# A change to a kernel

A Trainium2 kernel in raw Bass. Each change is traced through the code before it is run; then its result is given, and at the end why.

## The inputs

From the reference program:

~~~python
kernel_name = 'mk_decoder_preln_d1_seqx_r4_e7ee21'
~~~

The reference program's inputs, by name, type and shape:

~~~text
x: float32 [4, 1024, 256]
ctx_1024: float32 [4, 77, 256]
mask_BxSxS2_ik0: int32 [4, 1024, 77]
L0_attn_qkv_w: float32 [768, 256]
L0_attn_qkv_b: float32 [768]
L0_attn_out_w: float32 [256, 256]
L0_attn_out_b: float32 [256]
L0_xattn_Wq: float32 [256, 256]
L0_xattn_bq: float32 [256]
L0_xattn_Wk: float32 [256, 256]
L0_xattn_bk: float32 [256]
L0_xattn_Wv: float32 [256, 256]
L0_xattn_bv: float32 [256]
L0_xattn_Wo: float32 [256, 256]
L0_xattn_bo: float32 [256]
L0_ffn_index_b: int32 [512]
L0_ffn_index_t: int32 [512]
L0_ffn_sw1: float32 [128, 256]
L0_ffn_sb1: float32 [128]
L0_ffn_sw2: float32 [128, 256]
L0_ffn_sb2: float32 [128]
L0_ffn_sw3: float32 [256, 128]
L0_ffn_sb3: float32 [256]
L0_ffn_s_ln_g: float32 [128]
L0_ffn_s_ln_b: float32 [128]
L0_ffn_sg_w: float32 [1, 256]
L0_ffn_sg_b: float32 [1]
L0_ffn_eg_w: float32 [8, 256]
L0_ffn_eg_b: float32 [8]
L0_ffn_exp_bias: float32 [8]
L0_ffn_ew1: float32 [8, 128, 256]
L0_ffn_eb1: float32 [8, 128]
L0_ffn_ew2: float32 [8, 128, 256]
L0_ffn_eb2: float32 [8, 128]
L0_ffn_ew3: float32 [8, 256, 128]
L0_ffn_eb3: float32 [8, 256]
L0_ffn_sel_ln_g: float32 [128]
L0_ffn_sel_ln_b: float32 [128]
~~~

## The kernel

This version passes the check below. Parts that the changes do not touch are left out, as marked.

~~~python
from collections import namedtuple
from contextlib import ExitStack
import concourse.bass as bass
from concourse import mybir
F32 = mybir.dt.float32
BF16 = mybir.dt.bfloat16
I32 = mybir.dt.int32
U32 = mybir.dt.uint32
ALU = mybir.AluOpType
ACT = mybir.ActivationFunctionType
P = 128
NB, S, D = 4, 1024, 256
TPB = S // P
NT = NB * TPB
CH = D // P
NH, HD = 16, 16
HC = NH // CH
HV = HD + 1
# ... lines 19 to 28 left out
GT = 4
NG = NT // GT
GW = GT * P
AHEAD = 8
# ... lines 33 to 36 left out
LAST = NG + NMG - 1
def wait(eng, sem, value):
    if value > 0:
        eng.wait_ge(sem, value)
def decoder_block(nc, A):
    ctx = ExitStack()
    with ctx:
# ... lines 44 to 60 left out
        w_out = sb("w_out", [P, CH, D])
# ... lines 62 to 109 left out
        vp = sb("vp", [P, 3, NH // 2, 96])
        k_tok = sb("k_tok", [P, 2, D])
        state = sb("state", [P, 3, CH, 2, HD])
        den = sb("den", [P, NH])
        rden = sb("rden", [P, 2, NH])
        rdx = sb("rdx", [P, D])
        rden_t = sb("rden_t", [P, 2, D])
        s_t = sb("s_t", [P, RG, 4, P])
        attn_t = sb("attn_t", [P, 2, CH, P])
        h2 = sb("h2", [P, 2, D])
        h2t = sb("h2t", [P, 2, CH, P])
# ... lines 121 to 213 left out
        bank = [ctx.enter_context(nc.psum_tensor(f"bank{i}", [P, 512], F32)) for i in range(4)]
# ... lines 215 to 217 left out
        x_in = [sem(f"x_in{g}") for g in range(NG)]
        mask_in = [sem(f"mask_in{g}") for g in range(2)]
        rows_stored = [sem(f"rows_stored{g}") for g in range(NG)]
        out_stored = sem("out_stored")
        (t1_done, qk_done, v_done, s_done, ktr_done, st_done, t2_done, sc_done, num_done, den_done, ptr_done,
         rdt_done, out_done, px_done, prep_pe, t3_done, x1_done, x12_done, ztr_done, y_done) = (
            sem(f"pe_{n}") for n in ("t1", "qk", "v", "s", "ktr", "st", "t2", "xscore", "num", "den", "ptr",
                                     "rdt", "out", "px", "prep", "t3", "x1", "x12", "ztr", "y"))
        (s_copied, h1_ready, h1t_ready, ktok_ready, qpar_ready, h2t_ready, exp_done, pt_ready, rdx_ready,
         rdt_ready, prep_act, h3_ready, h3t_ready, hx_ready, th_ready) = (
            sem(f"act_{n}") for n in ("s", "h1", "h1t", "ktok", "qpar", "h2t", "exp", "pt", "rdx", "rdt",
                                      "prep", "h3", "h3t", "hx", "th"))
        (x1_ready, x2_ready, stat_done, mv_ready, s_masked, qk_ready, qkc_ready, ksum_ready, state_ready,
         v_ready, max_done, nmx_ready, attn_ready, den_ready, rden_ready, rsum_done, xmask_ready, prep_dve,
         init_dve, first_stat, mv_first_ready, u_ready, z_ready, zstat_done, zmv_ready, out_ready) = (
            sem(f"dve_{n}") for n in ("x1", "x2", "stat", "mv", "s_masked", "qk", "qkc", "ksum", "state",
                                      "v", "max", "nmx", "attn", "den", "rden", "rsum", "xmask", "prep",
# ... lines 235 to 272 left out
        def is_tile(t):
            return 0 <= t < NT
        def is_group(n):
            return 0 <= n < NG
        def is_moe(n):
            return NG <= n <= LAST
# ... lines 279 to 283 left out
        def _(sp):
# ... lines 285 to 307 left out
            for g in range(3, NG):
                load(x[:, g * GT:(g + 1) * GT, :], x_v[g], x_in[g])
            sp.wait_ge(x1_ready, 1)
# ... lines 311 to 320 left out
            load(hs_v, zeros[:, :].unsqueeze(1).to_broadcast([P, NBLK, D]), zeroed)
# ... lines 322 to 333 left out
            for g in range(5, NG):
# ... lines 335 to 339 left out
            sp.wait_ge(out_stored, 16 * NG)
            sp.wait_ge(scattered, 16 * MT)
        @block.tensor
        def _(pe):
# ... lines 344 to 350 left out
            def qk_block(g, blk, dst):
                wait(pe, h1t_ready, GT * (g + 1))
                cb = BLOCKS[blk]
                for ch in range(CH):
                    mm = pe.matmul(dst[:, :], w_qkv[:, ch, cb * P:(cb + 1) * P], h1t[:, g % 3, ch, :],
                                   start=(ch == 0), stop=(ch == CH - 1))
                mm.then_inc(qk_done, 1)
            def values(t):
                wait(pe, h1t_ready, t + 1)
                for ch in range(CH):
                    mm = pe.matmul(bank[0][:, 0:D], h1t[:, (t // GT) % 3, ch, tok(t)], w_qkv[:, ch, 2 * D:3 * D],
                                   start=(ch == 0), stop=(ch == CH - 1))
                mm.then_inc(v_done, 1)
            def scores(t):
                slot = (t // GT) % 2
                wait(pe, qk_ready, 4 * (t // GT) + 2)
                wait(pe, qpar_ready, 4 * (t // GT + 1))
                wait(pe, s_masked, 2 * t)
                wait(pe, s_copied, 2 * t)
                for ch in range(CH):
                    for par in range(2):
                        for r in range(RG):
                            rows = slice(32 * r, 32 * r + 32)
                            col = (2 * ch + par) * P
                            mm = pe.matmul(sbank[r][:, col:col + P], kt(slot, ch)[rows, tok(t)],
                                           qpar(slot, ch, par)[rows, tok(t)], start=True, stop=True)
                mm.then_inc(s_done, 1)
            def from_state(t):
                slot = (t // GT) % 2
                wait(pe, h1t_ready, min(t + 1 + AHEAD + 1, NT))
                wait(pe, x2_ready, t - 2)
                wait(pe, state_ready, 2 * updates(t - 1) + 2)
                for ch in range(CH):
                    for r in range(RG):
                        rows = slice(32 * r, 32 * r + 32)
                        pe.matmul(bank[3][rows, ch * P:(ch + 1) * P],
                                  state[rows, (t - 1) % 3, ch, :, :].rearrange("p s e -> p (s e)"),
                                  qall(slot, ch)[rows, tok(t)], start=(ch == 0), stop=False, skip_group_check=True)
            def numerators(t):
                wait(pe, h1t_ready, min(t + 1 + AHEAD + 1, NT))
                wait(pe, x2_ready, t - 2)
                first = starts(t)
                wait(pe, s_masked, 2 * t + 2)
                wait(pe, s_pooled, 2 * t + 2)
                wait(pe, v_ready, t + 1)
                for ch in range(CH):
                    for par in range(2):
                        for r in range(RG):
                            head = HC * ch + 2 * r + par
                            v_of = vp[:, t % 3, head // 2, 32 * par:32 * par + 32]
                            mm = pe.matmul(bank[3][32 * r:32 * r + 32, ch * P:(ch + 1) * P], v_of,
                                           s_t[:, r, 2 * ch + par, :], start=(first and ch + par == 0),
                                           stop=(ch + par == 2), skip_group_check=True)
                mm.then_inc(num_done, 1)
            def step(pe, i):
                K, M, B, F, V = i, i - 1, i - 3, i + AHEAD, i + 1
                g = i // GT + 1
                if is_tile(M):
                    scores(M)
                if is_tile(B):
                    wait(pe, h2_ready, B + 1)
                    wait(pe, pt_ready, B)
                    for ch in range(CH):
                        mm = transpose(bank[1][:, ch * P:(ch + 1) * P], h2[:, B % 2, ch * P:(ch + 1) * P])
                    mm.then_inc(t2_done, 1)
# ... lines 416 to 424 stand in the diff
                        wait(pe, h2t_ready, B + 1)
                    for ch in range(CH):
                        mm = transpose(bank[1][:, ch * P:(ch + 1) * P], kt((K // GT) % 2, ch)[:, tok(K)])
                    mm.then_inc(ktr_done, 1)
                if is_tile(K):
                    wait(pe, qkc_ready, 2 * (K // GT) + 2)
                    wait(pe, rdt_ready, K)
                    for ch in range(CH):
                        mm = pe.matmul(bank[2][:, ch * HC:(ch + 1) * HC], qkc((K // GT) % 2, ch)[:, tok(K)], head8[:, :],
                                       start=(ch == 0), stop=(ch == CH - 1), skip_group_check=True)
                    mm.then_inc(den_done, 1)
# ... lines 436 to 442 stand in the diff
                    wait(pe, ktok_ready, K + 1)
                    wait(pe, den_ready, K + 1)
                    wait(pe, v_ready, K + 1)
                    for ch in range(CH):
                        for r in range(RG):
                            col = D + ch * 2 * HD
                            v_of = vp[:, K % 3, RG * ch + r, :].rearrange("p (s e) -> p s e", s=2)[:, :, 0:HD]
                            mm = pe.matmul(bank[2][32 * r:32 * r + 32, col:col + 2 * HD],
                                           k_tok[:, K % 2, ch * P + 32 * r:ch * P + 32 * r + 32], v_of,
                                           start=True, stop=True, skip_group_check=True)
                    mm.then_inc(st_done, 1)
                if is_tile(B):
                    if is_tile(K):
                        wait(pe, ktok_ready, K + 1)
                    wait(pe, h2t_ready, B + 1)
                    off = (B // TPB) * KX
                    for ch in range(CH):
# ... lines 460 to 465 stand in the diff
                    to_features(pe, i - NT)
                    gate_products(pe, i - NT - 1)
# ... lines 468 to 487 stand in the diff
                        wait(pe, attn_ready, M + 1)
                    pe.matmul(bank[3][:, 0:D], prob_t[:, B % 2, :], w_value[0:KX, B // TPB, :], start=True, stop=True)\
                        .then_inc(px_done, 1)
                if i == NT:
                    expert_bias(pe)
                    expert_means(pe, 0)
                elif i == NT + 1:
                    expert_means(pe, 1)
                    expert_means(pe, 2)
                elif i == NT + 2:
                    expert_means(pe, 3)
                if i >= NT:
                    y_products(pe, i - NT - 2)
            def prep(pe):
                pe.wait_ge(w_x_in, 16 * 7)
                pe.wait_ge(qk_ready, 4)
                for n, (w, out) in enumerate(((w_xk, 0), (w_xv, 2))):
                    for fo in range(CH):
                        for ec in range(CH):
                            mm = pe.matmul(sbank[out + fo][:, 0:NB * KX], w[:, ec, fo * P:(fo + 1) * P],
                                           ctx_t[:, ec, :], start=(ec == 0), stop=(ec == CH - 1))
                        mm.then_inc(prep_pe, 1)
                for eo in range(CH):
                    pe.wait_ge(prep_act, 2)
                    for fc in range(CH):
                        mm = pe.matmul(sbank[eo][:, 0:NB * KX], w_xq[:, fc, eo * P:(eo + 1) * P],
                                       xk_t[:, fc, :], start=(fc == 0), stop=(fc == CH - 1))
                    mm.then_inc(prep_pe, 1)
                pe.wait_ge(prep_act, 4)
                pe.wait_ge(prep_dve, 1)
                for fc in range(CH):
                    mm = pe.matmul(sbank[2][:, 0:NB * KX], bq_wide[:, fc, :], xk_t[:, fc, :],
                                   start=(fc == 0), stop=(fc == CH - 1))
                mm.then_inc(prep_pe, 1)
                for pr in range(2):
                    if pr:
                        pe.wait_ge(prep_act, 5)
                    for i in range(2):
                        bt = 2 * pr + i
                        for fc in range(CH):
                            mm = pe.matmul(sbank[3 - 3 * pr][0:KX, i * D:(i + 1) * D], xv_t[:, fc, bt * KX:(bt + 1) * KX],
                                           w_xo[:, fc, :], start=(fc == 0), stop=(fc == CH - 1))
                    mm.then_inc(prep_pe, 1)
                pe.wait_ge(prep_act, 6)
                pe.wait_ge(prep_dve, 3)
# ... lines 533 to 535 left out
            def to_features(pe, n):
# ... lines 537 to 546 left out
                elif is_moe(n):
                    wait(pe, h3t_ready, 2 * n)
                    pe.wait_ge(hs_loaded[n - NG], 16)
                    for ch in range(CH):
                        for j, b in enumerate(blocks_of(n - NG)):
                            mm = transpose(sbank[ch][:, j * P:(j + 1) * P], hs_in[:, b, ch * P:(ch + 1) * P])
                    mm.then_inc(t3_done, 1)
            def gate_products(pe, n, expert=None):
                if is_group(n):
# ... lines 556 to 558 left out
                    for blk in range(2):
                        for ch in range(CH):
                            mm = pe.matmul(sbank[2 + blk][:, :], w_12[:, ch, blk * HF:(blk + 1) * HF], h3t[:, n % 2, ch, :],
                                           start=(ch == 0), stop=(ch == CH - 1))
                        mm.then_inc((x1_done, x12_done)[blk], 1)
                elif is_moe(n):
                    k = n - NG
                    wait(pe, h3t_ready, 2 * (n + 1))
                    wait(pe, th_ready, NG)
                    wait(pe, z_ready, NG)
                    wait(pe, mz_ready, 2 * k)
                    for j, b in enumerate(blocks_of(k)):
# ... lines 571 to 574 left out
                        mm = pe.matmul(dst, block_hot[:, b:b + 1].to_broadcast([NE, P]), be_12[:, :], start=False, stop=True)
# ... lines 576 to 578 left out
            def z_features(pe, n):
                if is_moe(n):
                    k = n - NG
# ... lines 582 to 587 left out
            def y_products(pe, n, expert=None):
                if is_group(n):
                    wait(pe, x1_ready, NT)
# ... lines 591 to 603 left out
                elif is_moe(n):
                    k = n - NG
# ... lines 606 to 642 left out
            def route_ranks(pe):
# ... lines 644 to 647 left out
                for m in range(MT - 1):
                    later = onehot16[:, m:m + 1, :].to_broadcast([P, MT - 1 - m, NE])
# ... lines 650 to 672 left out
            for blk in range(4):
                qk_block(0, blk, sbank[blk])
            values(0)
# ... lines 676 to 693 left out
                    route_features(pe, 1)
                y_products(pe, q - 1)
            route_logits(pe)
            for q in (5, 6):
                to_features(pe, q + 1)
                gate_products(pe, q)
                y_products(pe, q - 1)
                if q == 5:
                    route_ranks(pe)
            onehot_features(pe)
            pe.wait_ge(block_ready, 1)
            expert = [pe.value_load(block_i[0:1, b:b + 1], min_val=0, max_val=NE - 1) for b in range(NBLK)]
            for q in range(7, LAST + 2):
                z_features(pe, q - 1)
                to_features(pe, q + 1)
                gate_products(pe, q, expert)
                y_products(pe, q - 1, expert)
                if q in (8, 9):
                    gathered_bias(pe, q - 8)
        @block.scalar
        def _(act):
            def copy(dst, src):
                return act.activation(dst, src, ACT.Copy)
            def flat(t):
                return t.rearrange("p c n -> p (c n)")
            def norm_h1(t, mean_rstd, rstd):
                wait(act, t1_done, t - 1)
                act.activation(h1[:, t % 2, :], x[:, t, :], ACT.Identity, bias=mean_rstd, scale=rstd)\
                    .then_inc(h1_ready, 1)
            def evict_h1(t, src):
                wait(act, t1_done, t + 1)
                copy(h1t[:, (t // GT) % 3, :, tok(t)], src[:, 0:D].rearrange("p (c n) -> p c n", c=CH))\
                    .then_inc(h1t_ready, 1)
            def parities(g, ch):
                for par in range(2):
                    wait(act, qk_ready, 4 * g + 3 + ch)
                    wait(act, s_done, GT * (g - 1))
                    act.activation(qpar(g % 2, ch, par), qall(g % 2, ch), ACT.Identity, scale=parity[:, par:par + 1])\
                        .then_inc(qpar_ready, 1)
            def step(act, i):
                K, M, B, F = i, i - 1, i - 3, i + AHEAD
                g, blk = i // GT + 1, i % GT
                if is_tile(F):
                    if i == 0:
                        act.wait_ge(first_chain, 12)
                        norm_h1(F, nr_first[:, AHEAD:AHEAD + 1], r_first[:, AHEAD:AHEAD + 1])
                    else:
                        wait(act, nr_ready, i)
                        norm_h1(F, nr[:, i - 1, 0:1], rr[:, i - 1, 0:1])
                if is_tile(M):
                    for r in range(2):
                        wait(act, s_done, M + 1)
                        wait(act, num_done, M)
                        copy(flat(s_t[:, r, :, :]), sbank[r][:, :]).then_inc(s_copied, 1)
                if is_tile(B):
                    wait(act, t2_done, B + 1)
                    wait(act, sc_done, B - 1)
                    copy(flat(h2t[:, B % 2]), bank[1][:, 0:D]).then_inc(h2t_ready, 1)
                if i == NT:
                    norm_h3(0)
                if i >= NT:
                    evict_features(i - NT)
                if is_tile(F):
                    evict_h1(F, bank[3])
                if is_tile(K):
# ... lines 759 to 766 stand in the diff
                    wait(act, rsum_done, B - 1)
                    act.activation(prob[:, B % 2, :], sc[:, B % 2, :], ACT.Exp, bias=nmx[:, B % 2:B % 2 + 1], scale=XSCALE,
                                   accum_out=psum_[:, B % 2:B % 2 + 1]).then_inc(exp_done, 1)
                    wait(act, ptr_done, B + 1)
                    wait(act, px_done, B - 1)
                    copy(prob_t[:, B % 2, :], bank[1][0:KX, 0:P]).then_inc(pt_ready, 1)
                if is_tile(K):
                    wait(act, rden_ready, K + 1)
                    wait(act, rdt_done, K)
                    copy(rdx[:, :].rearrange("p (h e) -> p h e", e=HD),
                         rden[:, K % 2, :].unsqueeze(2).to_broadcast([P, NH, HD])).then_inc(rdx_ready, 1)
# ... lines 778 to 783 stand in the diff
            def prep(act):
                act.wait_ge(w_x_in, 16 * 7)
                for n, (dst, i) in enumerate(((xk_t, 1), (xv_t, 2))):
                    for fo in range(CH):
                        act.wait_ge(prep_pe, 2 * n + fo + 1)
                        act.activation(dst[:, fo, :], sbank[2 * n + fo][:, 0:NB * KX], ACT.Identity,
                                       bias=b_xqkv[:, i, fo:fo + 1]).then_inc(prep_act, 1)
                for eo in range(CH):
                    act.wait_ge(prep_pe, 5 + eo)
                    copy(w_score[:, eo, :], sbank[eo][:, 0:NB * KX]).then_inc(prep_act, 1)
                act.wait_ge(prep_pe, 7)
                copy(c_score[:, :], sbank[2][:, 0:NB * KX]).then_inc(prep_act, 1)
            def norm_h3(G):
                if not is_group(G):
                    return
                for j in range(2):
                    t = GT * G + j
                    s = t + 4
                    wait(act, nr_ready, s + 1)
                    wait(act, t3_done, G)
                    wait(act, x2_ready, t + 1)
                    act.activation(h3[:, j, :], x[:, t, :], ACT.Identity, bias=nr[:, s, 2:3], scale=rr[:, s, 2:3])\
                        .then_inc(h3_ready, 1)
            def evict_features(n):
                if is_group(n) or is_moe(n):
                    size = P * (GT if is_group(n) else len(blocks_of(n - NG)))
                    for ch in range(CH):
                        wait(act, t3_done, n + 1)
                        wait(act, x12_done, n - 1)
                        copy(h3t[:, n % 2, ch, 0:size], sbank[ch][:, 0:size]).then_inc(h3t_ready, 1)
            def gates(n):
                if is_group(n):
                    wait(act, x1_done, n + 1)
                    wait(act, u_ready, n)
                    act.activation(hx, sbank[2][:, :], ACT.Identity, bias=hb_1[:, 0:1], scale=0.5).then_inc(hx_ready, 1)
                    wait(act, z_ready, n)
                    act.wait_ge(hx_ready, n + 1)
                    act.activation(th, hx, ACT.Tanh).then_inc(th_ready, 1)
                elif is_moe(n):
                    k = n - NG
                    for half in range(2):
                        size = min(2, len(blocks_of(k)) - 2 * half)
                        if half == 0:
                            act.wait_ge(mxa_done, k + 1)
                        else:
                            act.wait_ge(x12_done, n + 1)
# ... lines 830 to 833 left out
            def evict_z(n):
                if is_moe(n):
                    k = n - NG
# ... lines 837 to 839 left out
                    copy(z_t[:, n % 2, 0:size], bank[0][:, 0:size]).then_inc(mzt_ready, 1)
            def evict_routed(half):
                act.wait_ge(hgt_pe, half + 1)
                copy(hgt[:, 2 * half:2 * half + 2, :, :].rearrange("p m c n -> p (m c n)"), bank[3][:, :])\
# ... lines 844 to 849 left out
            act.dma_start(w_out[:, :, :], A["w_out"].rearrange("(c p) n -> p c n", p=P)).then_inc(w_attn_in, 16)
# ... lines 851 to 860 left out
            parities(0, 0)
            parities(0, 1)
# ... lines 863 to 865 left out
            for q in range(3, LAST + 2):
# ... lines 867 to 877 left out
                if q == 7:
                    act.wait_ge(oht_pe, 1)
                    copy(flat(onehot_t), bank[3][0:NE, 0:MT * P]).then_inc(oht_ready, 1)
# ... lines 881 to 883 left out
        def _(dve):
            def heads(t):
                return t.rearrange("p (a s e) -> p a s e", s=2, e=HD)
            def qk_evict(n, src):
                g, blk = n // 4, n % 4
                wait(dve, qk_done, n + 1)
                wait(dve, s_done, GT * (g - 1))
                wait(dve, num_done, GT * (g - 2))
                cb = BLOCKS[blk]
                dst = kt(g % 2, blk) if blk < 2 else qall(g % 2, blk - 2)
                dve.tensor_scalar(dst, src[:, :], b_qk[:, cb:cb + 1], EPS, ALU.add, ALU.max).then_inc(qk_ready, 1)
            def v_evict(t):
                wait(dve, v_done, t + 1)
                wait(dve, num_done, t - 2)
                v_of = vp[:, t % 3].rearrange("p a (s e) -> p a s e", s=2)[:, :, :, 0:HD]
                dve.tensor_tensor(v_of, heads(bank[0][:, 0:D]), heads(b_v[:, :]), ALU.add).then_inc(v_ready, 1)
            def sum_keys(g, ch):
                wait(dve, qk_ready, 4 * g + ch + 1)
                wait(dve, ksum_ready, 2 * g + ch - 1)
                wait(dve, qkc_ready, 2 * g - 2)
                before = 0.0 if g % 2 == 0 else ksum((g - 1) % 2, ch)[:, GW - 1:GW]
                dve.tensor_tensor_scan(ksum(g % 2, ch), kt(g % 2, ch), zero1[:, 0:1].to_broadcast([P, GW]), before,
                                       ALU.add, ALU.add).then_inc(ksum_ready, 1)
            def by_queries(g, ch):
                wait(dve, qk_ready, 4 * g + 3 + ch)
                wait(dve, ksum_ready, 2 * g + ch + 1)
                wait(dve, den_done, GT * (g - 1))
                dve.tensor_tensor(qkc(g % 2, ch), ksum(g % 2, ch), qall(g % 2, ch), ALU.mult).then_inc(qkc_ready, 1)
            def new_state(t):
# ... lines 913 to 916 left out
                added = bank[2][:, D:D + CH * 2 * HD].rearrange("p (c s e) -> p c s e", c=CH, s=2)
# ... lines 918 to 922 left out
                    else:
                        dve.scalar_tensor_tensor(out=now, in0=added[:, :, par, :], scalar=own,
                                                 in1=state[:, (t - 1) % 3, :, par, :], op0=ALU.mult, op1=ALU.add)\
                            .then_inc(state_ready, 1)
            def step(dve, i):
                K, M, X1, B, X2, V, L = i, i - 1, i - 2, i - 3, i - 4, i + 1, i + AHEAD + 1
                g = i // GT + 1
                if is_tile(X1):
                    wait(dve, out_done, X1 + 1)
                    wait(dve, x_biased, X1 + 1)
                    dve.tensor_tensor(x[:, X1, :], bank[0][:, 0:D], x[:, X1, :], ALU.add).then_inc(x1_ready, 1)
                norms = []
                if is_tile(L):
                    norms.append((0, L))
                if is_tile(X1):
                    norms.append((1, X1))
                if is_tile(X2):
                    norms.append((2, X2))
                    wait(dve, px_done, X2 + 1)
                    wait(dve, rsum_done, X2 + 1)
                    dve.scalar_tensor_tensor(out=x[:, X2, :], in0=bank[3][:, 0:D], scalar=rsum[:, X2 % 2:X2 % 2 + 1],
                                             in1=x[:, X2, :], op0=ALU.mult, op1=ALU.add).then_inc(x2_ready, 1)
                if is_tile(M):
                    for r in range(2, RG):
                        wait(dve, s_done, M + 1)
                        wait(dve, num_done, M)
                        dve.tensor_tensor(s_t[:, r, :, :], sbank[r][:, :].rearrange("p (s q) -> p s q", s=4),
                                          causal[:, :].unsqueeze(1).to_broadcast([P, 4, P]), ALU.mult)\
                            .then_inc(s_masked, 1)
                for k, t in norms:
                    if k == 0:
                        wait(dve, x_in[t // GT], 16)
                    elif k == 1:
                        wait(dve, x1_ready, t + 1)
                    else:
                        wait(dve, x2_ready, t + 1)
                    wait(dve, mv_ready, i)
                    last = dve.bn_stats(stats[:, k, :], x[:, t, :])
                if norms:
                    last.then_inc(stat_done, 1)
                    wait(dve, stat_done, i + 1)
                    for k, t in norms:
                        last = dve.bn_aggr(mv[:, i, k, :], stats[:, k, :])
                    last.then_inc(mv_ready, 1)
                if i % GT == GT - 1 and i // GT < NG:
                    G = i // GT
# ... lines 969 to 976 stand in the diff
                    dve.tensor_scalar(den[:, :], bank[2][:, 0:NH], EPS, None, ALU.max).then_inc(den_ready, 1)
                if is_tile(V):
                    v_evict(V)
                if is_tile(K):
                    wait(dve, den_ready, K + 1)
                    wait(dve, rdx_ready, K - 1)
                    dve.reciprocal(rden[:, K % 2, :], den[:, :]).then_inc(rden_ready, 1)
                if is_tile(B):
                    dve.wait_ge(init_pool, 1)
                    dve.wait_ge(sc_done, B + 1)
                    wait(dve, exp_done, B - 1)
                    dve.wait_ge(xbias_ready, B // GT + 1)
                    dve.tensor_tensor_reduce(sc[:, B % 2, :], bank[1][:, 0:KX], xbias[:, (B // GT) % 2, B % GT, :], 1.0, -LOW,
                                             ALU.add, ALU.max, mx[:, B % 2:B % 2 + 1]).then_inc(max_done, 1)
                if is_tile(K) and (K + 1) % TPB:
                    new_state(K)
                if is_tile(B):
# ... lines 994 to 999 stand in the diff
                    wait(dve, out_done, M - 1)
                    dve.tensor_tensor(attn_t[:, M % 2, :, :].rearrange("p c n -> p (c n)"), bank[3][:, 0:D],
                                      rden_t[:, M % 2, :], ALU.mult).then_inc(attn_ready, 1)
                if is_tile(B):
                    wait(dve, exp_done, B + 1)
                    dve.reciprocal(rsum[:, B % 2:B % 2 + 1], psum_[:, B % 2:B % 2 + 1]).then_inc(rsum_done, 1)
                if i >= NT:
                    if i == NT:
                        expert_constants()
                        expert_bias()
                        expert_weights(0)
                    elif i == NT + 1:
                        expert_weights(1)
                        expert_weights(2)
                    elif i == NT + 2:
                        expert_weights(3)
                    at(i - NT - 1)
                if g < NG:
                    if i % GT in (1, 2):
                        sum_keys(g, i % GT - 1)
                    if i % GT == 3:
                        for ch in range(CH):
                            by_queries(g, ch)
            def prep(dve):
                dve.wait_ge(w_x_in, 16 * 7)
                dve.tensor_copy(bq_wide[:, :, :], b_xqkv[:, 0, :].unsqueeze(2).to_broadcast([P, CH, P]))\
                    .then_inc(prep_dve, 1)
                dve.wait_ge(w_ffn_in, 16 * 7)
                dve.tensor_copy(lnb_wide[:, :], ln_b[:, 0:1].to_broadcast([P, P])).then_inc(prep_dve, 1)
                dve.tensor_scalar(hb_1[:, :], b_12[:, 0:1], 0.5, None, ALU.mult)
                dve.tensor_scalar(w_3c[:, :], w_3[:, :], ln_g[:, 0:1], None, ALU.mult).then_inc(prep_dve, 1)
                for pr in range(2):
                    dve.wait_ge(prep_pe, 8 + pr)
                    for i in range(2):
                        last = dve.tensor_tensor(w_value[:, 2 * pr + i, :], sbank[3 - 3 * pr][0:KX, i * D:(i + 1) * D],
                                                 b_xo[:, :], ALU.add)
                    last.then_inc(prep_dve, 1)
                dve.wait_ge(prep_pe, 10)
                dve.tensor_tensor(y_bias[:, :], sbank[1][:, 0:D], b_3[:, :], ALU.add)
                dve.tensor_tensor(w_3c[:, :], w_3c[:, :], sbank[1][:, D:2 * D], ALU.subtract).then_inc(prep_dve, 1)
            def y_evict(n):
                if is_group(n):
                    for j in range(GT):
                        t = GT * n + j
                        wait(dve, y_done, t + 2 - t % 2)
                        wait(dve, zr_ready, n + 1)
                        wait(dve, x2_biased, n + 1)
                        dve.scalar_tensor_tensor(out=x[:, t, :], in0=bank[1 + j // 2][:, (j % 2) * D:(j % 2 + 1) * D],
                                                 scalar=z_r[:, n % 2, j:j + 1], in1=x[:, t, :], op0=ALU.mult, op1=ALU.add)\
                            .then_inc(out_ready, 1)
                elif is_moe(n):
                    k = n - NG
                    for j, b in enumerate(blocks_of(k)):
                        wait(dve, y_done, min(NT + b + 2 - b % 2, NT + NBLK))
                        wait(dve, mr_ready, k + 1)
                        dve.tensor_scalar(ys[:, b, :], bank[1 + j // 2][:, (j % 2) * D:(j % 2 + 1) * D],
                                          m_r[:, k, j:j + 1], None, ALU.mult).then_inc(ys_ready, 1)
            def gated(n):
                if is_group(n):
                    wait(dve, th_ready, n + 1)
                    dve.scalar_tensor_tensor(out=hx, in0=th, scalar=1.0, in1=hx, op0=ALU.add, op1=ALU.mult)\
                        .then_inc(u_ready, 1)
                    wait(dve, x12_done, n + 1)
                    wait(dve, u_ready, n + 1)
                    wait(dve, y_done, GT * (n - 1))
                    dve.scalar_tensor_tensor(out=z_t[:, n % 2, :], in0=sbank[3][:, :], scalar=b_12[:, 1:2], in1=hx,
                                             op0=ALU.add, op1=ALU.mult).then_inc(z_ready, 1)
                elif is_moe(n):
                    k = n - NG
                    for half in range(2):
                        size = min(2, len(blocks_of(k)) - 2 * half)
                        x12 = sbank[2 + half][:, :].rearrange("p (b s n) -> p b s n", b=2, s=2)
# ... lines 1072 to 1103 left out
            def expert_constants():
# ... lines 1105 to 1107 left out
                dve.tensor_copy(lnb_cols[:, :, :].rearrange("p a b -> p (a b)")[:, 0:NE * NE:NE + 1],
                                ln_b[:, 1:2].to_broadcast([P, NE])).then_inc(cols_ready, 1)
                dve.tensor_scalar(g_wide[:, :], ln_g[:, 1:2].to_broadcast([P, P]), 1.0 / HF, None, ALU.mult)\
                    .then_inc(cols_ready, 1)
                dve.tensor_copy(causal16[:, :], causal[:, :]).then_inc(cols_ready, 1)
                dve.tensor_tensor_scan(iota12[:, :], zero1[:, 0:1].to_broadcast([P, 12]),
                                       one1[:, 0:1].to_broadcast([P, 12]), -1.0, ALU.add, ALU.add).then_inc(cols_ready, 1)
# ... lines 1115 to 1133 left out
            def add_gate_bias():
                dve.wait_ge(logit_pe, 1)
                logits = bank[3][:, 0:MT * 16].rearrange("p (m n) -> p m n", m=MT)[:, :, 0:NE + 1]
                dve.tensor_tensor(logit[:, :, :], logits, b_gate[:, :].unsqueeze(1).to_broadcast([P, MT, NE + 1]),
# ... lines 1138 to 1143 left out
            def choose_experts():
# ... lines 1145 to 1147 left out
                then_wait(dve.tensor_tensor(pick[:, :, :], score[:, :, 0:NE],
                                            b_pick[:, :].unsqueeze(1).to_broadcast([P, MT, NE]), ALU.add))
# ... lines 1150 to 1156 left out
                then_wait(dve.tensor_tensor(onehot[:, :, :], iota8[:, :].unsqueeze(1).to_broadcast([P, MT, NE]),
                                            best_f[:, :].unsqueeze(2).to_broadcast([P, MT, NE]), ALU.is_equal))
                dve.tensor_copy(onehot16[:, :, :], onehot[:, :, :]).then_inc(onehot_ready, 1)
            def choose_slots():
# ... lines 1161 to 1163 left out
                then_wait(dve.tensor_tensor(over[:, :, :], total.unsqueeze(2).to_broadcast([P, NE, MT]),
                                            iota128[:, :].unsqueeze(1).to_broadcast([P, NE, MT]), ALU.is_gt))
                then_wait(dve.tensor_reduce(blocks[:, :], over[:, :, :], mybir.AxisListType.X, ALU.add))
                then_wait(dve.tensor_tensor_scan(end_block[:, :], blocks[:, :], zero1[:, 0:1].to_broadcast([P, NE]), 0.0,
# ... lines 1168 to 1170 left out
                place_ins = dve.tensor_tensor(place[:, :, :], ranks, base[:, :].unsqueeze(1).to_broadcast([P, MT, NE]),
# ... lines 1172 to 1178 left out
                then_wait(dve.tensor_tensor(past[:, :, :], iota12[:, 0:NBLK].unsqueeze(2).to_broadcast([P, NBLK, NE]),
                                            end_block[:, :].unsqueeze(1).to_broadcast([P, NBLK, NE]), ALU.is_ge))
# ... lines 1181 to 1183 left out
                then_wait(dve.tensor_tensor(block_oh[:, :, :], iota8[0:NE, :].unsqueeze(1).to_broadcast([NE, NBLK, NE]),
                                            block_e[0:NE, 0:NBLK].unsqueeze(2).to_broadcast([NE, NBLK, NE]), ALU.is_equal))
                then_wait(dve.tensor_tensor(block_oh[:, :, :], block_oh[:, :, :],
                                            ident[0:NE, 0:NE].unsqueeze(1).to_broadcast([NE, NBLK, NE]), ALU.mult))
                dve.tensor_reduce(block_hot[:, 0:NBLK], block_oh[:, :, :], mybir.AxisListType.X, ALU.add)\
                    .then_inc(block_ready, 1)
            def weigh():
# ... lines 1191 to 1194 left out
                dve.tensor_tensor(pair_d[:, :, :], pair[:, :, :], pair_max[:, :].unsqueeze(2).to_broadcast([P, MT, 2]),
                                  ALU.subtract).then_inc(pair_ready, 1)
            def weights():
# ... lines 1198 to 1200 left out
                then_wait(dve.tensor_tensor(mix[:, :, :], pair_e[:, :, :],
                                            pair_r[:, :].unsqueeze(2).to_broadcast([P, MT, 2]), ALU.mult))
# ... lines 1203 to 1235 left out
            for n in range(4):
                qk_evict(n, sbank[n])
            v_evict(0)
            for ch in range(CH):
                sum_keys(0, ch)
            for ch in range(CH):
                by_queries(0, ch)
# ... lines 1243 to 1246 left out
            dve.tensor_copy(head8[:, :], own_wide[:, :].rearrange("p (h v) -> p h v", h=HC)[:, :, HD])\
# ... lines 1248 to 1274 left out
        def _(pool):
# ... lines 1276 to 1290 left out
            def step(pool, i):
                K, M, X1, X2, L = i, i - 1, i - 2, i - 4, i + AHEAD + 1
                if is_tile(M):
                    for r in range(2):
                        wait(pool, s_copied, 2 * M + r + 1)
                        pool.tensor_tensor(s_t[:, r, :, :], s_t[:, r, :, :],
                                           causal[:, :].unsqueeze(1).to_broadcast([P, 4, P]), ALU.mult)\
# ... lines 1298 to 1306 left out
                if is_tile(X1):
                    wait(pool, t2_done, X1 - 1)
                    wait(pool, x1_ready, X1 + 1)
# ... lines 1310 to 1314 left out
                if i % GT == GT - 1 and i // GT < NG:
# ... lines 1316 to 1320 left out
                    pool.tensor_tensor(xbias[:, G % 2, :, :], xbias[:, G % 2, :, :],
                                       c_score[:, off:off + KX].unsqueeze(1).to_broadcast([P, GT, KX]), ALU.add)\
# ... lines 1323 to 1335 left out
            def at(q):
                norm_h3(q + 2)
                if is_group(q):
# ... lines 1339 to 1342 left out
                    pool.tensor_tensor(tiles, tiles, y_bias[:, :].unsqueeze(1).to_broadcast([P, GT, D]), ALU.add)\
# ... lines 1344 to 1351 left out
                if is_moe(q):
                    k = q - NG
# ... lines 1354 to 1400 left out
            pool.wait_ge(rows_stored[NG - 1], 16 * GT)
# ... lines 1402 to 1413 left out
            pool.wait_ge(out_stored, 16 * NG)
# ... lines 1415 to 1423 left out
def kernel(**inputs):
# ... lines 1425 to 1430 left out
    both = lambda n, axis=1: np.concatenate([a[n + "1"], a[n + "2"]], axis=axis)
    arrays = {
# ... lines 1433 to 1437 left out
        "w_out": t(a["L0_attn_out_w"]),
# ... lines 1439 to 1463 left out
        "own_head": (p[:, None] // HD == np.arange(HC * HV)[None, :] // HV).astype(np.float32),
        "parity": np.stack([(p // HD) % 2 == 0, (p // HD) % 2 == 1], axis=1).astype(np.float32),
# ... lines 1466 to 1476 left out
~~~

## The check

Each version is built for the chip and then run in the instruction-level simulator with its race detector on. The run must end, and the outputs must be finite and agree with the reference within bounds. A version can fail by a data race, a semaphore race, a deadlock, NaN or inf, wrong values, a read of memory that it has not written, or a refusal by the build. The simulator fills memory that was never written with NaN and refuses most reads of bytes that still belong to an earlier tile.

## Change 1, to the kernel above

~~~diff
--- before.py
+++ after.py
@@ -416,9 +416,6 @@
                 if is_tile(F):
                     wait(pe, x2_ready, i - 3)
                     tr_h1(F, bank[3])
-                if g < NG:
-                    wait(pe, x1_ready, i - 1)
-                    qk_block(g, i % GT, bank[0])
                 if is_tile(K):
                     wait(pe, qk_ready, 4 * (K // GT) + 2)
                     if is_tile(B):
@@ -436,7 +433,6 @@
                 if is_tile(M) and not starts(M):
                     from_state(M)
                 if is_tile(V):
-                    wait(pe, qk_ready, min(4 * NG, 4 * g + i % GT + 1))
                     wait(pe, x1_ready, i - 1)
                     values(V)
                 if is_tile(K) and (K + 1) % TPB:
@@ -460,6 +456,9 @@
                         mm = pe.matmul(bank[1][:, 0:KX], h2t[:, B % 2, ch, :], w_score[:, ch, off:off + KX],
                                        start=(ch == 0), stop=(ch == CH - 1))
                     mm.then_inc(sc_done, 1)
+                if g < NG:
+                    wait(pe, v_ready, V + 1)
+                    qk_block(g, i % GT, bank[0])
                 if is_tile(M):
                     numerators(M)
                 if i >= NT:
@@ -468,20 +467,21 @@
                 if is_tile(B):
                     wait(pe, exp_done, B + 1)
                     transpose(bank[1][0:KX, 0:P], prob[:, B % 2, :]).then_inc(ptr_done, 1)
-                if is_tile(M):
-                    wait(pe, attn_ready, M + 1)
-                    if is_tile(V):
-                        wait(pe, v_ready, V + 1)
-                    for ch in range(CH):
-                        mm = pe.matmul(bank[0][:, 0:D], attn_t[:, M % 2, ch, :], w_out[:, ch, :],
-                                       start=(ch == 0), stop=(ch == CH - 1))
-                    mm.then_inc(out_done, 1)
                 if is_tile(K):
                     wait(pe, rdx_ready, K + 1)
                     wait(pe, state_ready, 2 * (updates(K) + ((K + 1) % TPB != 0)))
                     for ch in range(CH):
                         mm = transpose(bank[2][:, ch * P:(ch + 1) * P], rdx[:, ch * P:(ch + 1) * P])
                     mm.then_inc(rdt_done, 1)
+                if is_tile(M):
+                    wait(pe, attn_ready, M + 1)
+                    if is_tile(V):
+                        wait(pe, v_ready, V + 1)
+                    wait(pe, qk_ready, min(4 * NG, 4 * g + i % GT + 1))
+                    for ch in range(CH):
+                        mm = pe.matmul(bank[0][:, 0:D], attn_t[:, M % 2, ch, :], w_out[:, ch, :],
+                                       start=(ch == 0), stop=(ch == CH - 1))
+                    mm.then_inc(out_done, 1)
                 if is_tile(B):
                     wait(pe, pt_ready, B + 1)
                     if is_tile(M):
@@ -759,8 +759,6 @@
                     wait(act, ktr_done, K + 1)
                     wait(act, st_done, updates(K - 1))
                     copy(k_tok[:, K % 2, :], bank[1][:, 0:D]).then_inc(ktok_ready, 1)
-                if g < NG and blk >= 2:
-                    parities(g, blk - 2)
                 if is_tile(B):
                     wait(act, nmx_ready, B + 1)
                     wait(act, ptr_done, B - 1)
@@ -778,6 +776,8 @@
                     wait(act, rdt_done, K + 1)
                     wait(act, attn_ready, K - 1)
                     copy(rden_t[:, K % 2, :], bank[2][:, 0:D]).then_inc(rdt_ready, 1)
+                if g < NG and blk >= 2:
+                    parities(g, blk - 2)
                 if i >= NT:
                     norm_h3(i - NT + 1)
                     gates(i - NT - 1)
@@ -969,8 +969,6 @@
                     wait(dve, xbias_ready, G - 1)
                     dve.tensor_scalar(xbias[:, G % 2, :, :], xmask[:, GT * G:GT * (G + 1), :], 0, -FAR,
                                       ALU.is_equal, ALU.mult).then_inc(xmask_ready, 1)
-                if g < NG:
-                    qk_evict(4 * g + i % GT, bank[0])
                 if is_tile(K):
                     wait(dve, den_done, K + 1)
                     wait(dve, rden_ready, K)
@@ -994,6 +992,8 @@
                     wait(dve, max_done, B + 1)
                     dve.tensor_scalar(nmx[:, B % 2:B % 2 + 1], mx[:, B % 2:B % 2 + 1], -XSCALE, None, ALU.mult)\
                         .then_inc(nmx_ready, 1)
+                if g < NG:
+                    qk_evict(4 * g + i % GT, bank[0])
                 if is_tile(M):
                     wait(dve, num_done, M + 1)
                     wait(dve, rdt_ready, M + 1)
~~~

### Trace

1. Hunks in order.
- PE 416: `qk_block(g, i % GT, bank[0])` and `wait(pe, x1_ready, i - 1)` leave the early place.
- PE 436: `values(V)` loses its `qk_ready` wait.
- PE 460: `qk_block` follows the `sc_done` matmuls, behind `wait(pe, v_ready, V + 1)`.
- PE 468: the out matmul into `bank[0][:, 0:D]` moves behind the rdx transposes into `bank[2]` and gains the `qk_ready` wait.
- ACT: `parities(g, blk - 2)` moves behind the `rden_t` copy.
- DVE: `qk_evict` moves behind `nmx`.
No new names, shapes or space.

2. Numbers: NT = 32, NG = 8, `g < NG` for i = 0..27. Step i evicts n = 4g + i % 4 = i + 4. The prologue leaves `qk_done` = `qk_ready` = 4, `v_done` = `v_ready` = 1.

3. `bank[0]` chain in step i: `values(V)` → `v_evict(V)` → `qk_block` → `qk_evict` → out(M) → x1 add in step i+1.
- `values(V)` waits `x1_ready` ≥ i-1, the add of tile i-2, which read out(i-2).
- Is the evict of step i-1 finished? Out(i-2) of step i-1 waited `qk_ready` ≥ i+4, raised by that evict. At i = 1 no out exists in step 0 (M = -1), and `x1_ready` ≥ 0 emits nothing. Step 4 follows this.
- `qk_block` waits `v_ready` ≥ i+2, raised by `v_evict(i+1)`: i = 0 gives 2, i = 27 gives 29.
- `qk_evict` waits `qk_done` ≥ n+1: 5 at i = 0.
- Out(M) waits `qk_ready` ≥ min(32, i+5): 6 at i = 1, 32 at i = 27. For i = 28, g = 8 gives min(32, 33) = 32, already met.

4. Step 0 to step 1. `qk_evict(4, bank[0])` reads the bank in DVE step 0, and `values(2)` overwrites it in PE step 1. Does any PE wait order them?
- PE step 0 ends with `wait(pe, rdx_ready, 1)`. That follows `rden_ready` ≥ 1 from the reciprocal, which stands before `qk_evict` on DVE. No order from it.
- `scores(0)` waits `qk_ready` ≥ 2 and `qpar_ready` ≥ 4, both met by the prologue.
- `tr_h1(9)`: `x2_ready` ≥ -2 is nothing. Its body is left out, and h1 of tile 9 comes from `norm_h1` in ACT step 1 after `nr_ready` ≥ 1. The line that raises `nr_ready` is left out; the printed `mv_ready` increment of step 0 precedes `qk_evict`.
- The k transpose waits `qk_ready` ≥ 2; B = -2 skips the rest.
- The den matmul waits `qkc_ready` ≥ 2 (prologue) and `rdt_ready` ≥ 1. The `rden_t` copy of ACT step 0 waits `rdt_done` ≥ 1 and `attn_ready` ≥ -1, which is nothing. ACT step 0 holds no `parities`, since blk = 0.
- `from_state(0)` is skipped if `starts(0)` holds, tile 0 opening a batch; the definition is left out. `values(2)` itself waits only `h1t_ready` ≥ 3.
- `state_ready` waited in step 0 comes from `new_state(0)`, also ahead of `qk_evict` on DVE.
No printed wait reaches `qk_ready` ≥ 5 before `values(2)`. The removed wait demanded 6 there and covered it. The driver lines 676 to 693, which call `prep(pe)` somewhere, are left out. On the printed lines a TensorE write meets a VectorE read of `bank[0]` unordered; the Trainium skill, PSUM — Partial Sum Buffer, states that two engines on one bank and quadrant collide.

5. Step 1 to step 2 and later: out(0) waits `qk_ready` ≥ 6, the add of tile 0 waits `out_done` ≥ 1, and `values(3)` waits `x1_ready` ≥ 1. The chain holds through i = 30.

6. Deadlock on `v_ready`? `v_evict(V)` waits `v_done` and `num_done` ≥ i-1, both issued earlier on PE. Ahead of it DVE needs `den_done` ≥ K+1, `s_done`, `out_done` and `px_done` of earlier PE positions. No cycle.

7. Deadlock on `qk_evict`? Ahead of it DVE waits `sc_done` ≥ B+1 and `st_done`-side work, both before `qk_block`. It waits `s_done` ≥ 4(g-1) ≤ i, raised by `scores(i-1)`, and `num_done` ≥ 4(g-2). The attn multiply after it waits `num_done` ≥ M+1 and `rdt_ready` ≥ i, neither depending on out(M).

8. `parities` at the end of ACT step i: i = 2 waits `qk_ready` ≥ 7, which evict n = 6 of that step raises; i = 3 waits 8. `qpar_ready` for g = 1 is needed by `scores(4)` in step 5. `qall` overwrite: the evict at i = 6 (g = 2, slot 0) follows `from_state(3)` of step 4, closed by the `qk_done` wait on later matmuls, which complete in program order per TensorE: Matmul & The Clock Gate.

9. `sum_keys(g, 0)` at i % 4 = 1 waits `qk_ready` ≥ 4g+1, `by_queries` at i % 4 = 3 waits 4g+4; both still follow the evict in DVE order. The k transpose at K = 4 waits 6, met in step 1.

10. No cycle is found, and the steady-state `bank[0]` chain closes. The one gap is `values(2)` against `qk_evict(4, bank[0])` at the first step boundary. The forecast is a data race on `bank[0]`; a wait in the left-out driver lines could close it.

Verdict before the run: it fails with a data race (chance of passing: 27 in 100).

### Result

The version failed with a data race.

~~~text
PsumBankConflict: PSUM bank conflict (core 0): PE WRITE(bank0) and the earlier DVE READ(bank0) both use PSUM bank 4, partitions 0-31, and nothing orders them: the earlier instruction is DVE instruction #48 and engine PE is only synchronized with DVE instructions through #47.
Prior Instruction I-5571 : DVE TensorScalarPtr wait:S[pe_qk]>=5 out=[dt.float32@arena_set+4096:[[12288, 128], [1, 512]]] in=[dt.float32@bank0_set:[[512, 128], [1, 512]], dt.float32@b_qk_set+2:[[4, 128], [1, 1]], 0.000001] op0=AluOpType.add reverse0=False op1=AluOpType.max reverse1=False apply_transpose=False is_tensor_scalar_addr=False is_scalar_tensor_tensor=False is_tensor_tensor_scan=False negate_second_output=False  update:S[dve_qk]++1
Current Instruction I-329 :  PE Matmult wait:S[act_h1t]>=3 out=[dt.float32@bank0_set:[[512, 128], [1, 256]]] in=[dt.float32@w_qkv_set+512:[[1536, 128], [1, 256]], dt.float32@h1t_set+256:[[3072, 128], [1, 128]]] start_tensor_calc=True stop_tensor_calc=False tile_size=(128, 128) tile_position=(0, 0) 
~~~

## Trying a fix

Step 4 found this fault. The PE write behind `act_h1t` >= 3 is `values(2)`; the DVE read behind `pe_qk` >= 5, instruction #48, is `qk_evict(4, bank[0])`. PE is ordered only through #47. The removed `qk_ready` wait needs its new count, `i + 4`.

~~~diff
--- before.py
+++ after.py
@@ -434,4 +434,5 @@
                     from_state(M)
                 if is_tile(V):
+                    wait(pe, qk_ready, min(4 * NG, 4 * g + i % GT))
                     wait(pe, x1_ready, i - 1)
                     values(V)
~~~

At i = 1 the wait asks for 5, the increment of `qk_evict(4, bank[0])`; at i = 0 it asks for 4, met by the prologue, and from i = 28 for 32. Each awaited evict belongs to the preceding step and needs only PE work issued before this wait, so no cycle arises. Later steps were already ordered through out(M). The remaining risk is a second fault, in the moved `parities` or out matmul, that the first one hid. Chance of passing: 88 in 100.

The patched version passed the check.

The run confirms that the patched version, not run on a chip, is free of the race; the wait cures it and keeps every move of the change. At i = 0 it is met, and from i = 2 it repeats order already given through `x1_ready`, so no further overlap is given up. "Each awaited evict belongs to the preceding step" is false at three places: i = 0 awaits the prologue's, and i = 29 and 30 await that of step 27.

## Why change 1 failed

The deciding rule, from the failing run's message and the Trainium skill, PSUM — Partial Sum Buffer: two engines on one bank and quadrant need an order between them. In the kernel before the change, the wait ahead of `values(V)`, `min(4 * NG, 4 * g + i % GT + 1)`, protected the pair.

A chip would be harmed where the two overlap: that page gives status 1004 and wrong reads (not run).

The trace in hindsight. Step 4 decided it: it listed the PE waits between step 0 and `values(2)` and found none that covers the eviction. Step 3 had exposed the gap at M = -1, and step 5 holds for the later boundaries.

Step 4 rested on left-out lines: the driver that calls `prep(pe)`, the increment of `nr_ready`, the body of `tr_h1` and the definition of `starts`. The message settles these doubts: none of them orders that eviction before the write. The trace named no second fault, and the patched version showed none.

To carry over. When the writers of a shared PSUM bank are reordered and a wait moves into a block guarded by a tile test, run the first trips by hand: a skipped block or a wait value of 0 or less can leave the next writer unordered with the last eviction.
